# A change to a kernel

A Trainium2 kernel in Tile for eight cores. Each change is traced through the code before it is run; then its result is given, and at the end why.

## The inputs

From the reference program:

~~~python
kernel_name = 'mk_flamingo_gated_d1_seqx_r2_026acd'
~~~

The reference program's inputs, by name, type and shape, before any split over the cores:

~~~text
x: bfloat16 [2, 1024, 2048]
ctx_4096: bfloat16 [2, 2048, 2048]
g_xattn: bfloat16 [1]
g_ffn: bfloat16 [1]
L0_xattn_x1_scale: bfloat16 [1]
L0_xattn_x1_zp: bfloat16 [1]
L0_xattn_x2_scale: bfloat16 [1]
L0_xattn_x2_zp: bfloat16 [1]
L0_ffn_U: bfloat16 [2048, 512]
L0_ffn_S: bfloat16 [512]
L0_ffn_V: bfloat16 [2048, 512]
~~~

## The kernel

This version passes the check below.

~~~python
import concourse.bass as bass
import concourse.tile as tile
from concourse import mybir
from concourse.libnrt import get_dma_mask_from_physical, logical_to_physical_core_id
from concourse.masks import make_identity
F32 = mybir.dt.float32
BF16 = mybir.dt.bfloat16
F16 = mybir.dt.float16
ALU = mybir.AluOpType
ACT = mybir.ActivationFunctionType
ENG = mybir.EngineType
POOL = ENG.Pool
P = 128
D = 2048
TOK = 512
NT = TOK // P
KT = D // P
KH = KT // 2
C = 1024
NB = C // 512
CK = C // P
R = 512
RK = R // P
OFF = 1024.0
EPS = 1e-5
GROUPS = [list(range(8))]
def input_shard_spec():
    return {
        "x": ("core_a", ("core_b", "hbm"), None),
        "ctx_4096": ("core_a", None, "hbm"),
        "L0_ffn_U": ("hbm", ("core_a", "core_b")),
        "L0_ffn_V": ("hbm", None),
        "L0_ffn_S": (("core_a", "core_b"),),
    }
def kernel(tc, ins, outs):
    nc = tc.nc
    x, ctx = ins["x"], ins["ctx_4096"]
    U, S, V = ins["L0_ffn_U"], ins["L0_ffn_S"], ins["L0_ffn_V"]
    out = outs[0]
    with (
        tc.tile_pool(name="const", bufs=1) as cp,
        tc.tile_pool(name="big", bufs=1) as bp,
        tc.tile_pool(name="work", bufs=2) as wp,
        tc.tile_pool(name="small", bufs=2) as mp,
        tc.tile_pool(name="pmm", bufs=4, space=bass.MemoryType.PSUM) as pmm,
        tc.tile_pool(name="ptr", bufs=2, space=bass.MemoryType.PSUM) as ptr,
        tc.tile_pool(name="ph", bufs=1, space=bass.MemoryType.PSUM) as ph,
    ):
        xo = [bp.tile([P, D], BF16, name=f"xo{j}") for j in range(2)]
        xr = [bp.tile([P, 2 * C], BF16, name=f"xr{j}") for j in range(2)]
        q1T = [[bp.tile([P, 2 * KH * P], F16, name=f"q1T{j}_{f}") for f in range(2)] for j in range(2)]
        q2 = [bp.tile([P, C], F16, name=f"q2_{i}") for i in range(KT)]
        vt = bp.tile([P, CK, R], BF16, name="vt")
        cs = cp.tile([P, RK], F32, name="cs")
        rsum = [bp.tile([P, 2], F32, name=f"rsum{j}") for j in range(2)]
        part = [cp.tile([P, 2], F32, name=f"part{j}") for j in range(2)]
        cs_peer = bp.tile([P, RK], F32, name="cs_peer")
        ut = bp.tile([P, CK, P], BF16, name="ut")
        uT = bp.tile([P, RK * C], BF16, name="uT")
        recv = [bp.tile([P, 8, C], BF16, name=f"recv{t}") for t in range(NT)]
        peer = [bp.tile([P, R // 2 + 2], F32, name=f"peer{t}") for t in range(NT)]
        sc1 = cp.tile([P, 2], BF16, name="sc1")
        sc2 = cp.tile([P, 2], BF16, name="sc2")
        sc3 = cp.tile([P, 2], BF16, name="sc3")
        f1 = cp.tile([P, 4], F32, name="f1")
        f2 = cp.tile([P, 4], F32, name="f2")
        nz1 = cp.tile([P, 1], F32, name="nz1")
        th = cp.tile([P, 2], F32, name="th")
        coef = cp.tile([P, 2], F32, name="coef")
        sv = cp.tile([P, 1], BF16, name="sv")
        sg = cp.tile([P, 1], F32, name="sg")
        epst = cp.tile([P, 1], F32, name="epst")
        warm = cp.tile([P, 1], F32, name="warm")
        ident = cp.tile([P, P], F16, name="ident")
        identb = cp.tile([P, P], BF16, name="identb")
        onesb = cp.tile([P, P], BF16, name="onesb")
        dummy = cp.tile([P, 512], F16, name="dummy")
        ps, xbs, x1s, sums_, x1Ts, pays, hss = {}, {}, {}, {}, {}, {}, {}
        def stats(j):
            st = mp.tile([P, 4, 6], F32, name="st")
            for i in range(4):
                nc.vector.bn_stats(st[:, i, :], xo[j][:, i * 512:(i + 1) * 512])
            mv = mp.tile([P, 2], F32, name="mv")
            nc.vector.bn_aggr(mv[:], st[:])
            rs = mp.tile([P, 3], F32, name="rs")
            nc.scalar.activation(rs[:, 0:1], mv[:, 1:2], ACT.Sqrt, bias=epst[:])
            return mv, rs
        def chain(mv, rs):
            nc.vector.reciprocal(rs[:, 0:1], rs[:, 0:1])
            nc.vector.tensor_tensor(rs[:, 1:2], rs[:, 0:1], f1[:, 2:3], op=ALU.mult)
            nc.vector.scalar_tensor_tensor(rs[:, 2:3], in0=mv[:, 0:1], scalar=rs[:, 1:2], in1=f1[:, 3:4], op0=ALU.mult, op1=ALU.subtract)
        def affine(i, act):
            src = q2[i][:].bitcast(BF16)
            if act:
                nc.scalar.activation(q2[i][:], src, ACT.Identity, scale=f2[:, 2:3], bias=f2[:, 3:4])
            else:
                nc.vector.tensor_scalar(q2[i][:], src, f2[:, 2:3], f2[:, 3:4], op0=ALU.mult, op1=ALU.add)
        def clip(dst, src):
            nc.vector.tensor_scalar(dst, src, OFF, OFF + 255.0, op0=ALU.max, op1=ALU.min)
        def q1s(t, i):
            at = (t % 2) * C + (i % KH) * P
            return q1T[t // 2][i // KH][:, at:at + P]
        def mm(t, i, ns=range(NB)):
            if t not in ps:
                ps[t] = {}
            for n in ns:
                if i == 0:
                    ps[t][n] = pmm.tile([P, 512], F32, name="mm")
                nc.tensor.matmul(ps[t][n][:], lhsT=q1s(t, i), rhs=q2[i][:, n * 512:(n + 1) * 512], start=(i == 0), stop=(i == KT - 1))
        def xbias(t):
            bias = mp.tile([P, 1], F32, name="bias")
            nc.vector.tensor_tensor(bias[:], rsum[t // 2][:, t % 2:t % 2 + 1], coef[:, 1:2], op=ALU.mult)
            xbs[t] = wp.tile([P, C], F32, name="xb")
            nc.scalar.activation(xbs[t][:], xr[t // 2][:, (t % 2) * C:(t % 2 + 1) * C], ACT.Identity, bias=bias[:])
        def evac1(t, n):
            if n == 0:
                x1s[t] = wp.tile([P, C], BF16, name="x1", bufs=3)
                sums_[t] = mp.tile([P, 2 * NB], F32, name="sums", bufs=3)
            sl = slice(n * 512, (n + 1) * 512)
            nc.vector.scalar_tensor_tensor(x1s[t][:, sl], in0=ps[t][n][:], scalar=coef[:, 0:1], in1=xbs[t][:, sl], op0=ALU.mult, op1=ALU.add, accum_out=sums_[t][:, 2 * n:2 * n + 1])
        def tx1(t, n):
            if n == 0:
                x1Ts[t] = wp.tile([P, CK, P], BF16, name="x1T")
            pt = ptr.tile([P, 4, P], BF16, name="pt")
            for j in range(4):
                nc.tensor.transpose(pt[:, j, :], x1s[t][:, (n * 4 + j) * P:(n * 4 + j + 1) * P], identb[:])
            nc.scalar.copy(x1Ts[t][:, n * 4:(n + 1) * 4, :], pt[:])
        def squares(t, n):
            junk = wp.tile([P, 512], BF16, name="junk", bufs=1)
            nc.scalar.activation(junk[:], x1s[t][:, n * 512:(n + 1) * 512], ACT.Square, accum_out=sums_[t][:, 2 * n + 1:2 * n + 2])
        def keep_warm(n):
            wps = ptr.tile([P, 512], F32, name="pt")
            for _ in range(n):
                nc.tensor.matmul(wps[:], lhsT=dummy[:, 0:P], rhs=dummy[:], start=True, stop=True)
        hps = {}
        def ffn1_part(t, rr, kk, whole=True):
            b = 0 if whole else rr[0] // 2
            if (t, b) not in hps:
                hps[t, b] = ph.tile([P, RK, P], F32, name="hp" if b == 0 else "pr")
            for r in rr:
                for k in kk:
                    first = k == 0 and (whole or r == rr[0])
                    last = k == CK - 1 and (whole or r == rr[-1])
                    nc.tensor.matmul(hps[t, b][:, r, :], lhsT=vt[:, k, r * P:(r + 1) * P], rhs=x1Ts[t][:, k, :], start=first, stop=last)
        def pay_part(t, rr, whole=True):
            if t not in pays:
                pays[t] = wp.tile([P, R // 2 + 2], F32, name="pay", bufs=NT)
                nc.vector.tensor_tensor(pays[t][:, R // 2:], sums_[t][:, 0:2], sums_[t][:, 2:4], op=ALU.add)
            a, b = rr[0] * P // 2, (rr[-1] + 1) * P // 2
            return nc.scalar.copy(pays[t][:, a:b].bitcast(BF16), hps[t, 0 if whole else rr[0] // 2][:, rr[0]:rr[-1] + 1, :].rearrange("p a b -> p (a b)"))
        def ffn1(t):
            ffn1_part(t, range(RK), range(CK))
            pay_part(t, range(RK))
        with (
            tc.manual_schedule(engines={ENG.PE, ENG.DVE, ENG.Activation, ENG.SP, ENG.Pool}),
            tc.collective(
                replica_groups=GROUPS,
                shared_outs=[a[:] for a in recv + peer + q1T[0] + q1T[1] + xr + rsum + [uT, cs_peer]],
                sems=4 + 2 + 2 + (NT + 1) + (2 * NT + 1) + 1,
            ) as cc,
        ):
            *free_sems, done = cc.sems
            def places(arm):
                chip = arm.logical - arm.logical % 8
                return arm.logical % 8, [logical_to_physical_core_id(chip + i, arm.node_id_4) for i in range(8)]
            tally = []
            def settle(aps):
                for arm in tc.SwitchCoreId([POOL], n=256):
                    cc.wait_inc(done, sum(c.get(arm.logical % 8, 0) for c in tally), acquire_for_writing=aps, block_collective=True)
            def send(xors, fn, acquire):
                sem = free_sems.pop()
                total, count = None, {}
                tally.append(count)
                for arm in tc.SwitchCoreId([POOL], n=256):
                    r, phys = places(arm)
                    bits = 0
                    for dst, src in fn(r):
                        for xo_ in xors:
                            mask = get_dma_mask_from_physical(phys[r], phys[r ^ xo_])
                            cc.remote_dma(dst, src, remote_sem=sem, pid=phys[r ^ xo_] % 8, routing_id=arm.pa.rid, dma_engine_mask=mask, local_sem=done)
                            bits += mask.bit_count()
                    assert count.setdefault(r, bits) == bits
                    got = len(fn(r)) * sum(get_dma_mask_from_physical(phys[r ^ xo_], phys[r]).bit_count() for xo_ in xors)
                    assert total in (None, got)
                    total = got
                cc.wait_inc(sem, total, acquire=acquire)
            def gather(t, sl):
                sem = free_sems.pop()
                count = {}
                tally.append(count)
                for arm in tc.SwitchCoreId([POOL], n=256):
                    r, phys = places(arm)
                    masks = [get_dma_mask_from_physical(phys[i], phys[0]) for i in range(8)]
                    if r == 0:
                        cc.wait_inc(sem, sum(m.bit_count() for m in masks[1:]), acquire=[recv[t][:, 1:, sl]])
                    else:
                        cc.remote_dma(recv[t][:, r, sl], recv[t][:, 0, sl], remote_sem=sem, pid=phys[0] % 8, routing_id=arm.pa.rid, dma_engine_mask=masks[r], local_sem=done)
                        assert count.setdefault(r, masks[r].bit_count()) == masks[r].bit_count()
            def qpiece(j, p, rs):
                q = wp.tile([P, C], F16, name="q", bufs=4)
                nc.vector.tensor_scalar(q[:], xo[j][:, p * C:(p + 1) * C], rs[:, 1:2], rs[:, 2:3], op0=ALU.mult, op1=ALU.subtract)
                clip(q[:], q[:])
                return q
            def tpiece(j, p, q, split=False):
                pt = ptr.tile([P, C], F16, name="pt")
                for i in range(KH):
                    nc.tensor.transpose(pt[:, i * P:(i + 1) * P], q[:, i * P:(i + 1) * P], ident[:])
                if split:
                    nc.scalar.activation(q1T[j][p][:, bass.ds(slot_act, C // 2)], pt[:, 0:C // 2], ACT.Identity, bias=nz1[:])
                    nc.vector.tensor_scalar(q1T[j][p][:, bass.ds(mid_dve, C // 2)], pt[:, C // 2:], nz1[:], None, op0=ALU.add)
                else:
                    nc.scalar.activation(q1T[j][p][:, bass.ds(slot_act, C)], pt[:], ACT.Identity, bias=nz1[:])
            def spiece(j, p):
                def fn(r):
                    s = (r % 2) * C
                    return [(q1T[j][p][:, s:s + C],) * 2]
                send([1], fn, [q1T[j][p][:]])
            def clip2(i):
                clip(q2[i][:], q2[i][:])
            def qsum(j, p, q):
                junk = wp.tile([P, C], F16, name="qjunk", bufs=1)
                nc.vector.tensor_scalar(junk[:], q[:], f1[:, 3:4], None, op0=ALU.subtract, op1=ALU.add, accum_out=part[j][:, p:p + 1])
            def sres(j):
                def fn(r):
                    s, d = (1 - r % 2) * C, (r % 2) * C
                    return [(xr[j][:, d:d + C], xo[j][:, s:s + C]), (rsum[j][:, r % 2:r % 2 + 1],) * 2]
                nc.vector.tensor_copy(xr[j][:, bass.ds(h_dve, C)], xo[j][:, bass.ds(h_dve, C)])
                nc.vector.tensor_tensor(rsum[j][:, bass.ds(hs_dve, 1)], part[j][:, 0:1], part[j][:, 1:2], op=ALU.add)
                send([1], fn, [xr[j][:], rsum[j][:]])
            def pay_send(t, a, b):
                send([1], lambda r: [(peer[t][:, a:b], pays[t][:, a:b])], [peer[t][:, a:b]])
            def take(t, a, b):
                if t not in hss:
                    hss[t] = (wp.tile([P, R], BF16, name="hs"), mp.tile([P, 4], F32, name="tot"))
                nc.vector.tensor_tensor(hss[t][0][:, 2 * a:2 * b], pays[t][:, a:b].bitcast(BF16), peer[t][:, a:b].bitcast(BF16), op=ALU.add)
            def moments(t):
                tot = hss[t][1]
                nc.vector.tensor_tensor(tot[:, 0:2], pays[t][:, R // 2:], peer[t][:, R // 2:], op=ALU.add)
                nc.vector.tensor_scalar(tot[:, 0:2], tot[:, 0:2], 1.0 / D, None, op0=ALU.mult)
                nc.vector.tensor_tensor(tot[:, 2:3], tot[:, 0:1], tot[:, 0:1], op=ALU.mult)
                nc.vector.tensor_tensor(tot[:, 2:3], tot[:, 1:2], tot[:, 2:3], op=ALU.subtract)
                nc.scalar.activation(tot[:, 2:3], tot[:, 2:3], ACT.Sqrt, bias=epst[:])
                nc.vector.reciprocal(tot[:, 3:4], tot[:, 2:3])
            def receive(t):
                take(t, 0, R // 2)
                moments(t)
            o = out.rearrange("a (b s j p) (h c) -> j s p (a b) h c", b=2, s=2, j=2, p=P, h=2)
            pos = {}
            def ffn2_mm(t, lo, hi, rr):
                if (t, lo) not in pos:
                    pos[t, lo] = pmm.tile([P, 512], F32, name="mm")
                for r in rr:
                    nc.tensor.matmul(pos[t, lo][:, 0:hi - lo], lhsT=hss[t][0][:, r * P:(r + 1) * P], rhs=uT[:, r * C + lo:r * C + hi], start=(r == 0), stop=(r == RK - 1))
            def ffn2_out(t, lo, hi):
                sl = slice(lo, hi)
                nc.vector.scalar_tensor_tensor(recv[t][:, 0, sl], in0=pos[t, lo][:, 0:hi - lo], scalar=hss[t][1][:, 3:4], in1=x1s[t][:, sl], op0=ALU.mult, op1=ALU.add)
                gather(t, sl)
                for h in range(2):
                    nc.sync.dma_start(out=o[t // 2, t % 2, :, :, h, sl], in_=recv[t][:, h::2, sl], cond=is0)
            def ffn2(t, n):
                ffn2_mm(t, n * 512, (n + 1) * 512, range(RK))
                ffn2_out(t, n * 512, (n + 1) * 512)
            def load_x(j, n):
                w = D // n
                for i in range(n):
                    nc.sync.dma_start(out=xo[j][:, i * w:(i + 1) * w], in_=x[0, j * P:(j + 1) * P, i * w:(i + 1) * w])
            def load_c(i):
                nc.sync.dma_start(out=q2[i][:].bitcast(BF16), in_=ctx[0, i * P:(i + 1) * P, :])
            load_x(0, 4)
            def load_s(dst, names):
                for i, nm in enumerate(names):
                    nc.sync.dma_start(out=dst[:, i:i + 1], in_=ins[nm][:].partition_broadcast(P))
            load_s(sc1, ["L0_xattn_x1_scale", "L0_xattn_x1_zp"])
            load_c(0)
            load_s(sc2, ["L0_xattn_x2_scale", "L0_xattn_x2_zp"])
            nc.vector.memset(dummy[:], 0.0)
            nc.vector.memset(epst[:], EPS)
            nc.scalar.activation(warm[:], epst[:], ACT.Sqrt)
            for i in range(1, 8):
                load_c(i)
            pid_act = nc.scalar.partition_id()
            pid_dve = nc.vector.partition_id()
            slot_act = nc.scalar.snap((pid_act % 2) * C)
            h_dve = nc.vector.snap((pid_dve % 2) * C)
            mid_dve = nc.vector.snap((pid_dve % 2) * C + C // 2)
            hs_dve = nc.vector.snap(pid_dve % 2)
            make_identity(nc, ident[:])
            make_identity(nc, identb[:])
            nc.gpsimd.memset(onesb[:], 1.0)
            wps = ph.tile([P, 512], F32, name="hp")
            for _ in range(18):
                nc.tensor.matmul(wps[:], lhsT=dummy[:, 0:P], rhs=dummy[:], start=True, stop=True)
            mv, rs = stats(0)
            nc.vector.tensor_copy(f1[:, 0:2], sc1[:])
            nc.vector.reciprocal(f1[:, 2:3], f1[:, 0:1])
            nc.vector.tensor_scalar(f1[:, 3:4], f1[:, 1:2], OFF, None, op0=ALU.add)
            nc.vector.reciprocal(rs[:, 0:1], rs[:, 0:1])
            nc.vector.tensor_copy(f2[:, 0:2], sc2[:])
            nc.vector.tensor_tensor(rs[:, 1:2], rs[:, 0:1], f1[:, 2:3], op=ALU.mult)
            nc.vector.reciprocal(f2[:, 2:3], f2[:, 0:1])
            nc.vector.scalar_tensor_tensor(rs[:, 2:3], in0=mv[:, 0:1], scalar=rs[:, 1:2], in1=f1[:, 3:4], op0=ALU.mult, op1=ALU.subtract)
            nc.vector.tensor_scalar(f2[:, 3:4], f2[:, 1:2], OFF, None, op0=ALU.add)
            nc.vector.tensor_scalar(nz1[:], f1[:, 3:4], -1.0, None, op0=ALU.mult)
            affine(0, True)
            qa = qpiece(0, 0, rs)
            qb = qpiece(0, 1, rs)
            tpiece(0, 0, qa, True)
            spiece(0, 0)
            nc.vector.memset(q2[8][:, 0:1], 0.0)
            tpiece(0, 1, qb)
            spiece(0, 1)
            keep_warm(6)
            clip2(0)
            affine(1, False)
            clip2(1)
            for i in (2, 4, 6):
                affine(i + 1, True)
                affine(i, False)
                clip2(i)
                if i == 4:
                    qsum(0, 0, qa)
                clip2(i + 1)
            for i in range(8, 12):
                load_c(i)
            nc.sync.dma_start(out=vt[:], in_=V.rearrange("(k p) r -> p k r", p=P))
            load_c(12)
            load_c(13)
            load_x(1, 2)
            load_c(14)
            load_c(15)
            load_s(sc3, ["g_xattn", "g_ffn"])
            nc.sync.dma_start(out=ut[:], in_=U.rearrange("(p k) r -> p k r", p=P))
            nc.sync.dma_start(out=sv[:], in_=S.rearrange("(p o) -> p o", o=1))
            is0 = nc.sync.snap(nc.sync.partition_id() == 0)
            qsum(0, 1, qb)
            sres(0)
            affine(9, True)
            affine(8, False)
            clip2(8)
            affine(10, False)
            clip2(10)
            clip2(9)
            affine(11, True)
            clip2(11)
            blk_act = nc.scalar.snap((pid_act // 2) * C)
            nc.vector.tensor_tensor(coef[:, 0:1], f1[:, 0:1], f2[:, 0:1], op=ALU.mult)
            def both(a, b):
                for i in range(a, b):
                    mm(0, i)
                    mm(1, i)
            both(0, 9)
            pc = ph.tile([P, RK], F32, name="pr")
            for r in range(RK):
                for k in range(CK):
                    nc.tensor.matmul(pc[:, r:r + 1], lhsT=vt[:, k, r * P:(r + 1) * P], rhs=onesb[:, 0:1], start=(r == k == 0), stop=(r == RK - 1 and k == CK - 1))
            nc.scalar.copy(cs[:], pc[:])
            send([1], lambda r: [(cs_peer[:], cs[:])], [cs_peer[:]])
            affine(13, True)
            affine(12, False)
            clip2(12)
            clip2(13)
            both(9, 12)
            mv1, rs1 = stats(1)
            csum = cp.tile([P, RK], BF16, name="csum")
            nc.vector.tensor_tensor(csum[:], cs[:], cs_peer[:], op=ALU.add)
            chain(mv1, rs1)
            diag = cp.tile([P, RK, P], BF16, name="diag")
            nc.vector.tensor_tensor(diag[:], identb[:].unsqueeze(1).to_broadcast([P, RK, P]), csum[:].unsqueeze(2).to_broadcast([P, RK, P]), op=ALU.mult)
            qa = qpiece(1, 0, rs1)
            affine(15, True)
            affine(14, False)
            clip2(14)
            clip2(15)
            qb = qpiece(1, 1, rs1)
            both(12, 13)
            pb = ph.tile([P, R], F32, name="hp")
            nc.tensor.matmul(pb[:], lhsT=onesb[:], rhs=diag[:].rearrange("p a b -> p (a b)"), start=True, stop=True)
            cmr = cp.tile([P, R], BF16, name="cmr")
            nc.scalar.activation(cmr[:], pb[:], ACT.Copy, scale=1.0 / D)
            nc.scalar.activation(th[:], sc3[:], ACT.Tanh)
            nc.scalar.activation(warm[:], epst[:], ACT.Sqrt)
            both(13, 14)
            tpiece(1, 0, qa)
            spiece(1, 0)
            for i in range(14, 16):
                mm(0, i)
            tpiece(1, 1, qb)
            spiece(1, 1)
            for i in range(14, 16):
                mm(1, i)
            nc.vector.tensor_tensor(sg[:], sv[:], th[:, 1:2], op=ALU.mult)
            nc.vector.tensor_tensor(coef[:, 0:1], coef[:, 0:1], th[:, 0:1], op=ALU.mult)
            nc.vector.scalar_tensor_tensor(coef[:, 1:2], in0=coef[:, 0:1], scalar=-1.0, in1=f2[:, 3:4], op0=ALU.mult, op1=ALU.mult)
            xbias(0)
            xbias(1)
            def center(a, b):
                nc.vector.tensor_tensor(vt[:, a:b, :], vt[:, a:b, :], cmr[:].unsqueeze(1).to_broadcast([P, b - a, R]), op=ALU.subtract)
            def block(buf):
                def fn(r):
                    s = (r // 2) * C
                    return [(buf[:, s:s + C],) * 2]
                send([2, 4, 6], fn, [buf[:]])
            center(0, 4)
            pt = ptr.tile([P, CK * P], BF16, name="pt")
            for k in range(CK):
                nc.tensor.transpose(pt[:, k * P:(k + 1) * P], ut[:, k, :], identb[:])
            nc.scalar.activation(uT[:, bass.ds(blk_act, C)].rearrange("p (i k) -> p i k", k=CK), pt[:].rearrange("p (k i) -> p i k", k=CK), ACT.Copy, scale=sg[:])
            block(uT)
            def mms(t, a, b, ns=range(NB)):
                for i in range(a, b):
                    mm(t, i, ns)
            whole = (0, R // 2 + 2)
            evac1(0, 0)
            evac1(0, 1)
            center(4, 8)
            evac1(1, 0)
            evac1(1, 1)
            qsum(1, 0, qa)
            qsum(1, 1, qb)
            sres(1)
            mms(2, 0, 2)
            tx1(0, 0)
            tx1(0, 1)
            squares(0, 0)
            squares(0, 1)
            mms(2, 2, 4)
            ffn1(0)
            pay_send(0, *whole)
            xbias(2)
            mms(2, 4, 6)
            tx1(1, 0)
            tx1(1, 1)
            squares(1, 0)
            squares(1, 1)
            mms(2, 6, 8)
            receive(0)
            ffn1(1)
            pay_send(1, *whole)
            xbias(3)
            mms(2, 8, 10)
            ffn2(0, 0)
            ffn2(0, 1)
            receive(1)
            mms(2, 10, 16)
            evac1(2, 0)
            evac1(2, 1)
            ffn2(1, 0)
            ffn2(1, 1)
            mms(3, 0, 6, [0])
            tx1(2, 0)
            tx1(2, 1)
            squares(2, 0)
            squares(2, 1)
            mms(3, 6, 11, [0])
            ffn1(2)
            pay_send(2, *whole)
            mms(3, 11, 16, [0])
            evac1(3, 0)
            receive(2)
            mms(3, 0, 6, [1])
            tx1(3, 0)
            squares(3, 0)
            ffn2(2, 0)
            mms(3, 6, 12, [1])
            ffn2(2, 1)
            mms(3, 12, 16, [1])
            evac1(3, 1)
            ffn1_part(3, range(2), range(4), False)
            ffn1_part(3, range(2, RK), range(4), False)
            tx1(3, 1)
            keep_warm(1)
            ffn1_part(3, range(2), range(4, CK), False)
            squares(3, 1)
            pay_part(3, range(2), False)
            pay_send(3, 0, P)
            ffn1_part(3, range(2, RK), range(4, CK), False)
            pay_part(3, range(2, RK), False)
            pay_send(3, P, R // 2 + 2)
            keep_warm(9)
            take(3, 0, P)
            take(3, P, R // 2)
            moments(3)
            pieces = [(0, 256), (256, 512), (512, 1024)]
            for lo, hi in pieces:
                ffn2_mm(3, lo, hi, range(2))
            for lo, hi in pieces:
                ffn2_mm(3, lo, hi, range(2, RK))
                ffn2_out(3, lo, hi)
            settle([a[:] for a in q1T[0] + q1T[1] + xo + rsum + [uT, cs] + recv] + [pays[t][:] for t in range(NT)])
~~~

## The check

Each version is built for the chip and then run in the instruction-level simulator with its race detector on. The run must end, and the outputs must be finite and agree with the reference within bounds. A version can fail by a data race, a semaphore race, a deadlock, NaN or inf, wrong values, a read of memory that it has not written, or a refusal by the build. The simulator fills memory that was never written with NaN and refuses most reads of bytes that still belong to an earlier tile. Tile gives a tile its slot at its first write; tiles of one tag take their slots in the order in which the code first writes them, while other ready work may be reordered; a deadlock over slots is found when the kernel is built.

## Change 1, to the kernel above

~~~diff
--- before.py
+++ after.py
@@ -16,6 +16,7 @@
 NT = TOK // P
 KT = D // P
 KH = KT // 2
+KQ = KT // 4
 C = 1024
 NB = C // 512
 CK = C // P
@@ -48,7 +49,7 @@
     ):
         xo = [bp.tile([P, D], BF16, name=f"xo{j}") for j in range(2)]
         xr = [bp.tile([P, 2 * C], BF16, name=f"xr{j}") for j in range(2)]
-        q1T = [[bp.tile([P, 2 * KH * P], F16, name=f"q1T{j}_{f}") for f in range(2)] for j in range(2)]
+        q1T = [[bp.tile([P, 2 * KQ * P], F16, name=f"q1T{j}_{f}") for f in range(4)] for j in range(2)]
         q2 = [bp.tile([P, C], F16, name=f"q2_{i}") for i in range(KT)]
         vt = bp.tile([P, CK, R], BF16, name="vt")
         cs = cp.tile([P, RK], F32, name="cs")
@@ -98,8 +99,8 @@
         def clip(dst, src):
             nc.vector.tensor_scalar(dst, src, OFF, OFF + 255.0, op0=ALU.max, op1=ALU.min)
         def q1s(t, i):
-            at = (t % 2) * C + (i % KH) * P
-            return q1T[t // 2][i // KH][:, at:at + P]
+            at = (t % 2) * KQ * P + (i % KQ) * P
+            return q1T[t // 2][i // KQ][:, at:at + P]
         def mm(t, i, ns=range(NB)):
             if t not in ps:
                 ps[t] = {}
@@ -145,18 +146,18 @@
         def pay_part(t, rr, whole=True):
             if t not in pays:
                 pays[t] = wp.tile([P, R // 2 + 2], F32, name="pay", bufs=NT)
-                nc.vector.tensor_tensor(pays[t][:, R // 2:], sums_[t][:, 0:2], sums_[t][:, 2:4], op=ALU.add)
-            a, b = rr[0] * P // 2, (rr[-1] + 1) * P // 2
+                nc.vector.tensor_tensor(pays[t][:, 0:2], sums_[t][:, 0:2], sums_[t][:, 2:4], op=ALU.add)
+            a, b = 2 + rr[0] * P // 2, 2 + (rr[-1] + 1) * P // 2
             return nc.scalar.copy(pays[t][:, a:b].bitcast(BF16), hps[t, 0 if whole else rr[0] // 2][:, rr[0]:rr[-1] + 1, :].rearrange("p a b -> p (a b)"))
         def ffn1(t):
             ffn1_part(t, range(RK), range(CK))
-            pay_part(t, range(RK))
+            return pay_part(t, range(RK))
         with (
             tc.manual_schedule(engines={ENG.PE, ENG.DVE, ENG.Activation, ENG.SP, ENG.Pool}),
             tc.collective(
                 replica_groups=GROUPS,
                 shared_outs=[a[:] for a in recv + peer + q1T[0] + q1T[1] + xr + rsum + [uT, cs_peer]],
-                sems=4 + 2 + 2 + (NT + 1) + (2 * NT + 1) + 1,
+                sems=6 + 2 + 2 + (NT + 1) + (2 * NT + 1) + 1,
             ) as cc,
         ):
             *free_sems, done = cc.sems
@@ -196,25 +197,28 @@
                     else:
                         cc.remote_dma(recv[t][:, r, sl], recv[t][:, 0, sl], remote_sem=sem, pid=phys[0] % 8, routing_id=arm.pa.rid, dma_engine_mask=masks[r], local_sem=done)
                         assert count.setdefault(r, masks[r].bit_count()) == masks[r].bit_count()
-            def qpiece(j, p, rs):
+            def qaffine(j, p, rs):
                 q = wp.tile([P, C], F16, name="q", bufs=4)
                 nc.vector.tensor_scalar(q[:], xo[j][:, p * C:(p + 1) * C], rs[:, 1:2], rs[:, 2:3], op0=ALU.mult, op1=ALU.subtract)
+                return q
+            def qpiece(j, p, rs):
+                q = qaffine(j, p, rs)
                 clip(q[:], q[:])
                 return q
             def tpiece(j, p, q, split=False):
                 pt = ptr.tile([P, C], F16, name="pt")
                 for i in range(KH):
                     nc.tensor.transpose(pt[:, i * P:(i + 1) * P], q[:, i * P:(i + 1) * P], ident[:])
+                nc.scalar.activation(q1T[j][2 * p][:, bass.ds(slot_act, 512)], pt[:, 0:512], ACT.Identity, bias=nz1[:])
                 if split:
-                    nc.scalar.activation(q1T[j][p][:, bass.ds(slot_act, C // 2)], pt[:, 0:C // 2], ACT.Identity, bias=nz1[:])
-                    nc.vector.tensor_scalar(q1T[j][p][:, bass.ds(mid_dve, C // 2)], pt[:, C // 2:], nz1[:], None, op0=ALU.add)
+                    nc.vector.tensor_scalar(q1T[j][2 * p + 1][:, bass.ds(slot_dve, 512)], pt[:, 512:], nz1[:], None, op0=ALU.add)
                 else:
-                    nc.scalar.activation(q1T[j][p][:, bass.ds(slot_act, C)], pt[:], ACT.Identity, bias=nz1[:])
-            def spiece(j, p):
+                    nc.scalar.activation(q1T[j][2 * p + 1][:, bass.ds(slot_act, 512)], pt[:, 512:], ACT.Identity, bias=nz1[:])
+            def spiece(j, *quarters):
                 def fn(r):
-                    s = (r % 2) * C
-                    return [(q1T[j][p][:, s:s + C],) * 2]
-                send([1], fn, [q1T[j][p][:]])
+                    s = (r % 2) * 512
+                    return [(q1T[j][f][:, s:s + 512],) * 2 for f in quarters]
+                send([1], fn, [q1T[j][f][:] for f in quarters])
             def clip2(i):
                 clip(q2[i][:], q2[i][:])
             def qsum(j, p, q):
@@ -232,10 +236,10 @@
             def take(t, a, b):
                 if t not in hss:
                     hss[t] = (wp.tile([P, R], BF16, name="hs"), mp.tile([P, 4], F32, name="tot"))
-                nc.vector.tensor_tensor(hss[t][0][:, 2 * a:2 * b], pays[t][:, a:b].bitcast(BF16), peer[t][:, a:b].bitcast(BF16), op=ALU.add)
+                nc.vector.tensor_tensor(hss[t][0][:, 2 * a:2 * b], pays[t][:, 2 + a:2 + b].bitcast(BF16), peer[t][:, 2 + a:2 + b].bitcast(BF16), op=ALU.add)
             def moments(t):
                 tot = hss[t][1]
-                nc.vector.tensor_tensor(tot[:, 0:2], pays[t][:, R // 2:], peer[t][:, R // 2:], op=ALU.add)
+                nc.vector.tensor_tensor(tot[:, 0:2], pays[t][:, 0:2], peer[t][:, 0:2], op=ALU.add)
                 nc.vector.tensor_scalar(tot[:, 0:2], tot[:, 0:2], 1.0 / D, None, op0=ALU.mult)
                 nc.vector.tensor_tensor(tot[:, 2:3], tot[:, 0:1], tot[:, 0:1], op=ALU.mult)
                 nc.vector.tensor_tensor(tot[:, 2:3], tot[:, 1:2], tot[:, 2:3], op=ALU.subtract)
@@ -255,8 +259,12 @@
                 sl = slice(lo, hi)
                 nc.vector.scalar_tensor_tensor(recv[t][:, 0, sl], in0=pos[t, lo][:, 0:hi - lo], scalar=hss[t][1][:, 3:4], in1=x1s[t][:, sl], op0=ALU.mult, op1=ALU.add)
                 gather(t, sl)
+            def store(t, lo, hi, after=None):
+                sl = slice(lo, hi)
                 for h in range(2):
-                    nc.sync.dma_start(out=o[t // 2, t % 2, :, :, h, sl], in_=recv[t][:, h::2, sl], cond=is0)
+                    st = nc.sync.dma_start(out=o[t // 2, t % 2, :, :, h, sl], in_=recv[t][:, h::2, sl], cond=is0)
+                    if after is not None:
+                        tc.add_manual_dep(st.ins, after.ins.name, mybir.DependencyInfo(mybir.DependencyClass.Sync, mybir.DependencyReason.DATA), reason="the exchange comes first on the DMA engines")
             def ffn2(t, n):
                 ffn2_mm(t, n * 512, (n + 1) * 512, range(RK))
                 ffn2_out(t, n * 512, (n + 1) * 512)
@@ -276,13 +284,14 @@
             nc.vector.memset(dummy[:], 0.0)
             nc.vector.memset(epst[:], EPS)
             nc.scalar.activation(warm[:], epst[:], ACT.Sqrt)
-            for i in range(1, 8):
+            for i in range(1, 7):
                 load_c(i)
+            load_s(sc3, ["g_xattn", "g_ffn"])
             pid_act = nc.scalar.partition_id()
             pid_dve = nc.vector.partition_id()
-            slot_act = nc.scalar.snap((pid_act % 2) * C)
+            slot_act = nc.scalar.snap((pid_act % 2) * 512)
             h_dve = nc.vector.snap((pid_dve % 2) * C)
-            mid_dve = nc.vector.snap((pid_dve % 2) * C + C // 2)
+            slot_dve = nc.vector.snap((pid_dve % 2) * 512)
             hs_dve = nc.vector.snap(pid_dve % 2)
             make_identity(nc, ident[:])
             make_identity(nc, identb[:])
@@ -303,13 +312,15 @@
             nc.vector.tensor_scalar(nz1[:], f1[:, 3:4], -1.0, None, op0=ALU.mult)
             affine(0, True)
             qa = qpiece(0, 0, rs)
-            qb = qpiece(0, 1, rs)
+            qb = qaffine(0, 1, rs)
             tpiece(0, 0, qa, True)
             spiece(0, 0)
-            nc.vector.memset(q2[8][:, 0:1], 0.0)
+            spiece(0, 1)
+            nc.vector.memset(q2[7][:, 0:1], 0.0)
+            clip(qb[:], qb[:])
             tpiece(0, 1, qb)
-            spiece(0, 1)
-            keep_warm(6)
+            spiece(0, 2, 3)
+            keep_warm(5)
             clip2(0)
             affine(1, False)
             clip2(1)
@@ -320,18 +331,19 @@
                 if i == 4:
                     qsum(0, 0, qa)
                 clip2(i + 1)
-            for i in range(8, 12):
+            for i in range(7, 12):
                 load_c(i)
-            nc.sync.dma_start(out=vt[:], in_=V.rearrange("(k p) r -> p k r", p=P))
+            load_x(1, 2)
             load_c(12)
             load_c(13)
-            load_x(1, 2)
+            nc.sync.dma_start(out=vt[:], in_=V.rearrange("(k p) r -> p k r", p=P))
             load_c(14)
             load_c(15)
-            load_s(sc3, ["g_xattn", "g_ffn"])
+            nc.sync.dma_start(out=sv[:], in_=S.rearrange("(p o) -> p o", o=1))
             nc.sync.dma_start(out=ut[:], in_=U.rearrange("(p k) r -> p k r", p=P))
-            nc.sync.dma_start(out=sv[:], in_=S.rearrange("(p o) -> p o", o=1))
             is0 = nc.sync.snap(nc.sync.partition_id() == 0)
+            nc.scalar.activation(th[:], sc3[:], ACT.Tanh)
+            nc.scalar.activation(warm[:], epst[:], ACT.Sqrt)
             qsum(0, 1, qb)
             sres(0)
             affine(9, True)
@@ -341,66 +353,62 @@
             clip2(10)
             clip2(9)
             affine(11, True)
+            nc.vector.tensor_tensor(coef[:, 0:1], f1[:, 0:1], f2[:, 0:1], op=ALU.mult)
+            nc.vector.tensor_tensor(coef[:, 0:1], coef[:, 0:1], th[:, 0:1], op=ALU.mult)
+            nc.vector.scalar_tensor_tensor(coef[:, 1:2], in0=coef[:, 0:1], scalar=-1.0, in1=f2[:, 3:4], op0=ALU.mult, op1=ALU.mult)
             clip2(11)
+            mv1, rs1 = stats(1)
+            xbias(0)
+            xbias(1)
+            chain(mv1, rs1)
+            qa = qpiece(1, 0, rs1)
+            affine(12, False)
+            clip2(12)
+            affine(13, True)
+            qb = qpiece(1, 1, rs1)
+            clip2(13)
             blk_act = nc.scalar.snap((pid_act // 2) * C)
-            nc.vector.tensor_tensor(coef[:, 0:1], f1[:, 0:1], f2[:, 0:1], op=ALU.mult)
             def both(a, b):
                 for i in range(a, b):
                     mm(0, i)
                     mm(1, i)
-            both(0, 9)
+            both(0, 12)
+            tpiece(1, 0, qa)
+            spiece(1, 0, 1)
             pc = ph.tile([P, RK], F32, name="pr")
             for r in range(RK):
                 for k in range(CK):
                     nc.tensor.matmul(pc[:, r:r + 1], lhsT=vt[:, k, r * P:(r + 1) * P], rhs=onesb[:, 0:1], start=(r == k == 0), stop=(r == RK - 1 and k == CK - 1))
-            nc.scalar.copy(cs[:], pc[:])
+            nc.vector.tensor_copy(cs[:], pc[:])
             send([1], lambda r: [(cs_peer[:], cs[:])], [cs_peer[:]])
-            affine(13, True)
-            affine(12, False)
-            clip2(12)
-            clip2(13)
-            both(9, 12)
-            mv1, rs1 = stats(1)
+            affine(14, False)
+            clip2(14)
+            affine(15, False)
+            clip2(15)
+            for i in range(12, 16):
+                mm(0, i)
+            tpiece(1, 1, qb)
+            spiece(1, 2, 3)
             csum = cp.tile([P, RK], BF16, name="csum")
             nc.vector.tensor_tensor(csum[:], cs[:], cs_peer[:], op=ALU.add)
-            chain(mv1, rs1)
             diag = cp.tile([P, RK, P], BF16, name="diag")
             nc.vector.tensor_tensor(diag[:], identb[:].unsqueeze(1).to_broadcast([P, RK, P]), csum[:].unsqueeze(2).to_broadcast([P, RK, P]), op=ALU.mult)
-            qa = qpiece(1, 0, rs1)
-            affine(15, True)
-            affine(14, False)
-            clip2(14)
-            clip2(15)
-            qb = qpiece(1, 1, rs1)
-            both(12, 13)
+            nc.vector.tensor_tensor(sg[:], sv[:], th[:, 1:2], op=ALU.mult)
+            for i in range(12, 14):
+                mm(1, i)
             pb = ph.tile([P, R], F32, name="hp")
             nc.tensor.matmul(pb[:], lhsT=onesb[:], rhs=diag[:].rearrange("p a b -> p (a b)"), start=True, stop=True)
             cmr = cp.tile([P, R], BF16, name="cmr")
             nc.scalar.activation(cmr[:], pb[:], ACT.Copy, scale=1.0 / D)
-            nc.scalar.activation(th[:], sc3[:], ACT.Tanh)
-            nc.scalar.activation(warm[:], epst[:], ACT.Sqrt)
-            both(13, 14)
-            tpiece(1, 0, qa)
-            spiece(1, 0)
-            for i in range(14, 16):
-                mm(0, i)
-            tpiece(1, 1, qb)
-            spiece(1, 1)
             for i in range(14, 16):
                 mm(1, i)
-            nc.vector.tensor_tensor(sg[:], sv[:], th[:, 1:2], op=ALU.mult)
-            nc.vector.tensor_tensor(coef[:, 0:1], coef[:, 0:1], th[:, 0:1], op=ALU.mult)
-            nc.vector.scalar_tensor_tensor(coef[:, 1:2], in0=coef[:, 0:1], scalar=-1.0, in1=f2[:, 3:4], op0=ALU.mult, op1=ALU.mult)
-            xbias(0)
-            xbias(1)
             def center(a, b):
-                nc.vector.tensor_tensor(vt[:, a:b, :], vt[:, a:b, :], cmr[:].unsqueeze(1).to_broadcast([P, b - a, R]), op=ALU.subtract)
+                nc.vector.tensor_tensor(vt[:, :, a:b], vt[:, :, a:b], cmr[:, a:b].unsqueeze(1).to_broadcast([P, CK, b - a]), op=ALU.subtract)
             def block(buf):
                 def fn(r):
                     s = (r // 2) * C
                     return [(buf[:, s:s + C],) * 2]
                 send([2, 4, 6], fn, [buf[:]])
-            center(0, 4)
             pt = ptr.tile([P, CK * P], BF16, name="pt")
             for k in range(CK):
                 nc.tensor.transpose(pt[:, k * P:(k + 1) * P], ut[:, k, :], identb[:])
@@ -412,9 +420,10 @@
             whole = (0, R // 2 + 2)
             evac1(0, 0)
             evac1(0, 1)
-            center(4, 8)
+            center(0, R // 2)
             evac1(1, 0)
             evac1(1, 1)
+            center(R // 2, R)
             qsum(1, 0, qa)
             qsum(1, 1, qb)
             sres(1)
@@ -439,12 +448,15 @@
             xbias(3)
             mms(2, 8, 10)
             ffn2(0, 0)
+            store(0, 0, 512)
             ffn2(0, 1)
+            store(0, 512, C)
             receive(1)
             mms(2, 10, 16)
             evac1(2, 0)
             evac1(2, 1)
             ffn2(1, 0)
+            store(1, 0, 512)
             ffn2(1, 1)
             mms(3, 0, 6, [0])
             tx1(2, 0)
@@ -452,18 +464,20 @@
             squares(2, 0)
             squares(2, 1)
             mms(3, 6, 11, [0])
-            ffn1(2)
+            g = ffn1(2)
             pay_send(2, *whole)
+            store(1, 512, C, g)
             mms(3, 11, 16, [0])
             evac1(3, 0)
             receive(2)
-            mms(3, 0, 6, [1])
+            mms(3, 0, 8, [1])
             tx1(3, 0)
             squares(3, 0)
             ffn2(2, 0)
-            mms(3, 6, 12, [1])
+            store(2, 0, 512)
+            mms(3, 8, 13, [1])
             ffn2(2, 1)
-            mms(3, 12, 16, [1])
+            mms(3, 13, 16, [1])
             evac1(3, 1)
             ffn1_part(3, range(2), range(4), False)
             ffn1_part(3, range(2, RK), range(4), False)
@@ -472,18 +486,20 @@
             ffn1_part(3, range(2), range(4, CK), False)
             squares(3, 1)
             pay_part(3, range(2), False)
-            pay_send(3, 0, P)
+            pay_send(3, 0, P + 2)
             ffn1_part(3, range(2, RK), range(4, CK), False)
-            pay_part(3, range(2, RK), False)
-            pay_send(3, P, R // 2 + 2)
-            keep_warm(9)
+            g = pay_part(3, range(2, RK), False)
+            pay_send(3, P + 2, R // 2 + 2)
+            store(2, 512, C, g)
+            keep_warm(7)
             take(3, 0, P)
+            moments(3)
             take(3, P, R // 2)
-            moments(3)
             pieces = [(0, 256), (256, 512), (512, 1024)]
             for lo, hi in pieces:
                 ffn2_mm(3, lo, hi, range(2))
             for lo, hi in pieces:
                 ffn2_mm(3, lo, hi, range(2, RK))
                 ffn2_out(3, lo, hi)
+                store(3, lo, hi)
             settle([a[:] for a in q1T[0] + q1T[1] + xo + rsum + [uT, cs] + recv] + [pays[t][:] for t in range(NT)])
~~~

### Trace

1. The diff, hunk by hunk.
 - Constants: `KQ = KT // 4` = 4.
 - `q1T`: eight tiles `[P, 1024]` F16 instead of four `[P, 2048]`.
 - `q1s`: quarter index and offset.
 - `pay_part`: the moments move to columns 0:2, the payload to 2:258; `ffn1` returns the copy.
 - `sems=`: 4 becomes 6.
 - `qaffine` split from `qpiece`; `tpiece` writes quarters; `spiece` takes several quarters.
 - `take` and `moments`: shifted columns.
 - `store` split out of `ffn2_out`, with an optional manual dependency.
 - First loads: `range(1, 8)` becomes `range(1, 7)`; `sc3` loads earlier; `slot_act`, `slot_dve` step by 512.
 - First x pieces: `spiece(0, 0)`, `(0, 1)`, `(0, 2, 3)`; the memset moves from `q2[8]` to `q2[7]`.
 - Later loads: `range(8, 12)` becomes `range(7, 12)`; x, V, S and U reordered; tanh earlier.
 - Middle: `coef`, `xbias`, `stats(1)`, affines 12 to 15, `pc`, `csum` and `pb` reordered; `center` cuts columns.
 - Tail: stores placed, warm counts changed, final payload split at 130.

2. Quarter indexing. Is any byte of `q1T` addressed wrongly? For t=0, i=0: `at = 0`, tile 0. For t=1, i=5: `at = 512 + 128 = 640`, tile 1. For t=3, i=15: `at = 512 + 384 = 896`, tile `q1T[1][3]`, end 1024. The writers put 512 columns at `(pid % 2) * 512` into tiles `2*p` and `2*p+1`. The sender uses `s = (r % 2) * 512` over the same width, and the peer's half arrives at the other 512. Each tile is filled by the local half and the remote half. Total bytes are unchanged: 8 × 2 KiB against 4 × 4 KiB per partition. Addressing agrees.

3. Semaphores. Is there one for each send? The list holds 6+2+2+5+9+1 = 25; one becomes `done`, leaving 24. The pops are: `spiece` 5, `sres` 2, `cs` 1, `block` 1, `pay_send` 5, `gather` 2+2+2+3 = 9, total 23. No pop meets an empty list. One semaphore is not used, and no wait names it. For `spiece(0, 2, 3)`, `got` is `len(fn(r))` = 2 times the mask bits, matching two remote DMAs.

4. Payload columns. Can a sent range miss its writer? `pay_part(3, range(2))` gives a = 2, b = 130, and its first call also writes 0:2 from `sums_[3]`, after `squares(3, 1)` in the code. `pay_send(3, 0, P + 2)` carries 0:130. The second part gives 130:258, and `pay_send(3, P + 2, R // 2 + 2)` carries 130:258. `take(3, 0, P)` reads 2:130, `moments(3)` reads 0:2, and `take(3, P, R // 2)` reads 130:258. `whole` is 0:258. All columns have writers, and the `tot` tile exists from the first `take`.

5. The memset on `q2[7]` and the loads around it. Before the change, `for i in range(1, 8): load_c(i)` filled `q2[1]` to `q2[7]`, and the memset of `q2[8][:, 0:1]` held back `load_c(8)`. After it, `for i in range(1, 6+1)` fills `q2[1]` to `q2[6]`. With `q2[0]` loaded before, seven tiles are in. The next lines touching `q2[7]` are, in code order, `nc.vector.memset(q2[7][:, 0:1], 0.0)`, then the affine loop, then `for i in range(7, 12): load_c(i)`. Question: is `q2[7]` read between the memset and its load?

6. The affine loop is unchanged: `for i in (2, 4, 6):` with `affine(i + 1, True)`, `affine(i, False)`, `clip2(i)`, `clip2(i + 1)`.
 - First trip, i=2: tiles 3 and 2, both loaded by `range(1, 7)`.
 - Middle trip, i=4: tiles 5 and 4, both loaded.
 - Last trip, i=6: `affine(7, True)`, then `affine(6, False)`, `clip2(6)`, `clip2(7)`. Tile 6 is loaded; tile 7 is not.

7. Does anything else write `q2[7]` first? `affine(7, True)` is `nc.scalar.activation(q2[i][:], src, ACT.Identity, ...)` with `src = q2[i][:].bitcast(BF16)`, all 1024 columns in place. The only earlier write under that name is the memset of F16 column 0, two bytes of 2048 per partition. The pool `big` has one slot per name, so no older tile supplies data under it. Columns 1 to 1023 have no writer before that read.

8. Could the load be pulled ahead of the activation? Dependencies follow the code's accesses: the load comes after `affine(7, True)` and `clip2(7)` in code, so it is a later write to the same bytes and must wait for both. `tc.manual_schedule` also lists SP, Activation and DVE among its engines. A semaphore produced by tracking orders the load after the reads, so this is an ordered wrong access and not a race.

9. What remains afterwards? `load_c(7)` then overwrites `q2[7]` with raw BF16 context, and no affine or clip for tile 7 follows; the later affines are 8 to 15. `both(0, 12)` would use tile 7 as F16 bits of raw context. Values would therefore also be wrong at the end, but the read of unwritten bytes in step 7 occurs earlier.

10. Remaining places, briefly. `sc3` is loaded before `th`; `th` precedes the new `coef` multiplies; `sres(0)` precedes `xbias(0)`, whose `rsum` it acquires. `stats(1)` follows `load_x(1, 2)` in code. `sv` is loaded before `sg`. `tensor_copy(cs, pc)` has VectorE reading PSUM, which the Trainium skill's PSUM page allows. `center(0, 256)` and `center(256, 512)` together cover `vt` before `ffn1(0)`; `pc` read the uncentred `vt` earlier.

11. The `qb` clip now follows `spiece(0, 1)` but precedes `tpiece(0, 1, qb)`, and `qsum(0, 1, qb)` comes later, so both readers see clipped data. Each `store` follows its `gather`; the manual edges from `pay_part` copies run from earlier instructions to later ones, so they form no cycle.

12. Weighing. Indexing, counts and payload columns hold. The certain fault is `affine(7, True)`, which reads 1023 columns of `q2[7]` whose load is placed after it, on every schedule and every core. The raw tile left behind would be a second, later fault with wrong values, and NaN fill passing through the activation is the same read seen from its result. The expected first failure is a read of memory that was never written.

Verdict before the run: it reads memory that it has not written, or goes out of bounds (chance of passing: 3 in 100).

### Result

The version read memory that it had not written, or went out of bounds.

~~~text
concourse.bass_interp.WorkerFailure: Worker process crashed during simulation: 1 (exit code 1), 2 (exit code 1), 3 (exit code 1), 4 (exit code 1), 5 (exit code 1), 6 (exit code 1), 7 (exit code 1), 8 (exit code 1)
Worker 1 raised RuntimeError: Attempt to read data for sbuf tensor q2_7_134 (id: 25) accessed memory that's partially uninitialized
(The other workers' errors are in this exception's `raised`, and on stderr.)
~~~

## Trying a fix

Steps 6 to 8 found this fault: the message's `q2_7_134` is the tile `q2[7]`, read partly unwritten by `affine(7, True)` on all eight workers, and the `range(7, 12)` load follows in the code. A repair can place `load_c(7)` between the memset and the loop.

~~~diff
--- before.py
+++ after.py
@@ -318,4 +318,6 @@
             spiece(0, 1)
             nc.vector.memset(q2[7][:, 0:1], 0.0)
+            for i in range(7, 12):
+                load_c(i)
             clip(qb[:], qb[:])
             tpiece(0, 1, qb)
@@ -332,6 +334,4 @@
                     qsum(0, 0, qa)
                 clip2(i + 1)
-            for i in range(7, 12):
-                load_c(i)
             load_x(1, 2)
             load_c(12)
~~~

The load of `q2[7]` now overwrites the memset's column and fills all 1024 columns before `affine(7, True)` and `clip2(7)`, so no raw tile is left either. The order of DMAs on SP is unchanged, tiles 8 to 11 have no earlier user, and no semaphore or space is added. What remains is a second fault that the early crash hid, in the reordered middle or the manual store edges; their traced order shows none. Chance of passing: 90 in 100.

The patched version passed the check.

The run confirms that the move removes the unwritten read and that no second fault stops the version in the simulator; the patched version was not run on a chip. The patch cures the fault and adds no order beyond what the data needs: the SP queue keeps its order of DMAs, and the shortened first group of loads stays. Only `load_c(7)` had to move; tiles 8 to 11 could have stayed after the affine loop.

## Why change 1 failed

The deciding rule comes from the code and the message: program order fixes which write a read depends on, so a load written later is a later overwrite and cannot supply the read. Before the change, `range(1, 8)` loaded the loop's last tile, and the memset's tile, `q2[8]`, was loaded by `range(8, 12)` ahead of `affine(8, False)`. By the code a chip would be harmed (not run): raw context would overwrite the processed tile, and `both(0, 12)` would multiply its bits as F16.

The trace in hindsight. The forecast was right. Step 6 found that tile 7 is unloaded on the trip i=6, and step 7 that column 0 is its only written column; together they decided it. The result settles the unwritten read; the later pass of the patched version bears out steps 2 to 4, 10 and 11 in the simulator. The second fault, raw context left in tile 7 (step 9), was not reached, and the patched version does not have it.

To carry over. When a load is moved later in the code, check that it still stands before the first read of its tile. Where a loop reads the tiles, follow it to the highest index that it reaches, here `i + 1` = 7. A memset that only gates the load supplies no more than the bytes it writes.
